# Query/key split stage: four staging buffers, two of which share bytes with the routing scratch, and token-list scatters issued in double-buffered groups

A Trainium2 kernel in raw Bass, reviewed for correctness before it was run.

## The reference

~~~python
import numpy as np
import jax
import jax.numpy as jnp
def _softmax(x, axis=-1):
    return jax.nn.softmax(x, axis=axis)
def _gelu(x):
    return jax.nn.gelu(x, approximate=True)
def _silu(x):
    return jax.nn.silu(x)
def _sigmoid(x):
    return jax.nn.sigmoid(x)
def _layernorm(x, axis=-1, eps=1e-05):
    m = jnp.mean(x, axis=axis, keepdims=True)
    v = jnp.var(x, axis=axis, keepdims=True)
    return (x - m) / jnp.sqrt(v + eps)
def _scatter_add(tgt, idx, src, axis=0):
    return tgt.at[idx].add(src)
def _segment_sum(src, seg, n):
    return jax.ops.segment_sum(src, seg, n)
kernel_name = 'mk_prb_d1_jaxref_r4_cf31a5'
def setup_inputs(seed: int=0):
    np.random.seed(seed)
    _w = jnp.asarray
    def _L0_attn_setup():
        import jax, jax.numpy as jnp
        import numpy as np
        NUM_HEADS = 16
        FOCUS_FACTOR = 1.6
        HEAD_REGION = {0: 0, 1: 1, 2: 2}
        def _region_multipliers(seq_len: int, num_heads: int, factor: float) -> jnp.ndarray:
            first_end = max(1, seq_len // 3)
            second_end = max(first_end + 1, 2 * seq_len // 3)
            pos = jnp.arange(seq_len)
            regions = [pos < first_end, (pos >= first_end) & (pos < second_end), pos >= second_end]
            mult = np.ones((num_heads, seq_len), dtype=np.float32)
            mult = jnp.asarray(mult)
            for h, r in HEAD_REGION.items():
                if h < num_heads:
                    mult = mult.at[h].set(1.0 + (factor - 1.0) * regions[r].astype(jnp.float32))
            return mult
        key = jax.random.key(seed)
        k1, k2, k3, k4, k5 = jax.random.split(key, 5)
        B, S, D = (2, 512, 256)
        return {'hidden_states': jax.random.normal(k1, (B, S, D), dtype=jnp.float32), 'c_attn_w': jax.random.normal(k2, (D, 3 * D), dtype=jnp.float32) * 0.02, 'c_attn_b': jax.random.normal(k3, (3 * D,), dtype=jnp.float32) * 0.02, 'c_proj_w': jax.random.normal(k4, (D, D), dtype=jnp.float32) * 0.02, 'c_proj_b': jax.random.normal(k5, (D,), dtype=jnp.float32) * 0.02}
    _L0_attn_in = _L0_attn_setup()
    def _L0_ffn_setup():
        import jax, jax.numpy as jnp
        import numpy as np
        HID, FFN, E, K = (256, 1024, 8, 2)
        CAP_FACTOR = 1.25
        key = jax.random.key(seed)
        k1, k2, k3, k4 = jax.random.split(key, 4)
        B, T = (4, 512)
        x = jax.random.normal(k1, (B, T, HID), dtype=jnp.float32)
        router_w = jax.random.normal(k2, (E, HID), dtype=jnp.float32) * 0.02
        w1 = jax.random.normal(k3, (E, HID, FFN), dtype=jnp.float32) * 0.02
        w2 = jax.random.normal(k4, (E, FFN, HID), dtype=jnp.float32) * 0.02
        return {'x': x, 'router_w': router_w, 'w1': w1, 'w2': w2}
    _L0_ffn_in = _L0_ffn_setup()
    _d = {'L0_attn_hidden_states': _L0_attn_in['hidden_states'], 'L0_attn_c_attn_w': _L0_attn_in['c_attn_w'], 'L0_attn_c_attn_b': _L0_attn_in['c_attn_b'], 'L0_attn_c_proj_w': _L0_attn_in['c_proj_w'], 'L0_attn_c_proj_b': _L0_attn_in['c_proj_b'], 'L0_ffn_router_w': _L0_ffn_in['router_w'], 'L0_ffn_w1': _L0_ffn_in['w1'], 'L0_ffn_w2': _L0_ffn_in['w2']}
    _x0 = _d['L0_attn_hidden_states']
    _d['L0_attn_hidden_states'] = jax.random.normal(jax.random.fold_in(jax.random.key(seed), 1), (1, 4096, 256), dtype=_x0.dtype)
    del _x0
    return _d
def reference(L0_attn_hidden_states, L0_attn_c_attn_w, L0_attn_c_attn_b, L0_attn_c_proj_w, L0_attn_c_proj_b, L0_ffn_router_w, L0_ffn_w1, L0_ffn_w2):
    def _L0_attn_ref(hidden_states, c_attn_w, c_attn_b, c_proj_w, c_proj_b):
        import jax, jax.numpy as jnp
        import numpy as np
        NUM_HEADS = 16
        FOCUS_FACTOR = 1.6
        HEAD_REGION = {0: 0, 1: 1, 2: 2}
        def _region_multipliers(seq_len: int, num_heads: int, factor: float) -> jnp.ndarray:
            first_end = max(1, seq_len // 3)
            second_end = max(first_end + 1, 2 * seq_len // 3)
            pos = jnp.arange(seq_len)
            regions = [pos < first_end, (pos >= first_end) & (pos < second_end), pos >= second_end]
            mult = np.ones((num_heads, seq_len), dtype=np.float32)
            mult = jnp.asarray(mult)
            for h, r in HEAD_REGION.items():
                if h < num_heads:
                    mult = mult.at[h].set(1.0 + (factor - 1.0) * regions[r].astype(jnp.float32))
            return mult
        B, S, D = hidden_states.shape
        H = NUM_HEADS
        hd = D // H
        qkv = hidden_states @ c_attn_w + c_attn_b
        q, k, v = jnp.split(qkv, 3, axis=-1)
        def _reshape(x):
            return x.reshape(B, S, H, hd).transpose(0, 2, 1, 3)
        q, k, v = (_reshape(q), _reshape(k), _reshape(v))
        scores = jnp.einsum('bhqd,bhkd->bhqk', q, k) / jnp.sqrt(jnp.float32(hd))
        causal = jnp.tril(jnp.ones((S, S), dtype=bool))
        mask_value = jnp.finfo(scores.dtype).min
        scores = jnp.where(causal[None, None], scores, mask_value)
        attn = jax.nn.softmax(scores, axis=-1)
        mult = _region_multipliers(S, H, FOCUS_FACTOR)
        scaled = attn * mult[None, :, None, :]
        scaled = scaled / jnp.sum(scaled, axis=-1, keepdims=True)
        div_heads = jnp.zeros((H,), dtype=bool)
        for h in HEAD_REGION:
            if h < H:
                div_heads = div_heads.at[h].set(True)
        attn = jnp.where(div_heads[None, :, None, None], scaled, attn)
        out = jnp.einsum('bhqk,bhkd->bhqd', attn, v)
        out = out.transpose(0, 2, 1, 3).reshape(B, S, D)
        out = out @ c_proj_w + c_proj_b
        return out
    def _L0_ffn_ref(x, router_w, w1, w2):
        import jax, jax.numpy as jnp
        import numpy as np
        HID, FFN, E, K = (256, 1024, 8, 2)
        CAP_FACTOR = 1.25
        B, T, H = x.shape
        N = B * T
        x_flat = x.reshape(N, H)
        C = max(1, int(CAP_FACTOR * N / E * K))
        logits = x_flat @ router_w.T
        probs = jax.nn.softmax(logits, axis=-1)
        top_v, top_i = jax.lax.top_k(probs, K)
        top_v = top_v / jnp.sum(top_v, axis=-1, keepdims=True)
        out = jnp.zeros_like(x_flat)
        for k in range(K):
            eid = top_i[:, k]
            gate = top_v[:, k]
            onehot = jax.nn.one_hot(eid, E, dtype=jnp.int32)
            pos = jnp.take_along_axis(jnp.cumsum(onehot, axis=0), eid[:, None], axis=1)[:, 0] - 1
            keep = pos < C
            slot = jnp.where(keep, eid * C + pos, E * C)
            buf = jnp.zeros((E * C + 1, H), dtype=x.dtype).at[slot].add(x_flat * keep[:, None].astype(x.dtype))
            expert_in = buf[:E * C].reshape(E, C, H)
            h = jax.nn.gelu(jnp.einsum('ech,ehf->ecf', expert_in, w1), approximate=False)
            y = jnp.einsum('ecf,efh->ech', h, w2)
            tok = y.reshape(E * C, H)[jnp.minimum(slot, E * C - 1)]
            out = out + tok * (gate * keep.astype(x.dtype))[:, None]
        return out.reshape(B, T, H)
    x = L0_attn_hidden_states
    xn = _layernorm(x, axis=-1)
    x = x + _L0_attn_ref(xn, L0_attn_c_attn_w, L0_attn_c_attn_b, L0_attn_c_proj_w, L0_attn_c_proj_b) + _L0_ffn_ref(xn, L0_ffn_router_w, L0_ffn_w1, L0_ffn_w2)
    return x
_drawn_inputs = setup_inputs
def setup_inputs(seed=0):
    import zlib
    import numpy as np
    out = dict(_drawn_inputs(seed))
    spreads = {}
    factors = {'L0_attn_c_attn_w': 8.0,
     'L0_attn_c_attn_b': 7.628,
     'L0_attn_c_proj_w': 6.965,
     'L0_attn_c_proj_b': 12.15,
     'L0_ffn_router_w': 3.443,
     'L0_ffn_w1': 3.074,
     'L0_ffn_w2': 2.993}
    for name, (base, spread) in spreads.items():
        noise = np.random.default_rng([zlib.crc32(name.encode()), seed]).standard_normal(out[name].shape)
        drawn = base * np.exp(spread * noise) if base else spread * noise
        out[name] = jnp.asarray(drawn.astype(out[name].dtype))
    for name, factor in factors.items():
        out[name] = (out[name] * factor).astype(out[name].dtype)
    return out
~~~

## The kernel before

This version passed the check below.

Parts that the change does not touch are left out, as marked.

~~~python
import numpy as np
import concourse.bass as bass
from concourse import mybir
P = 128
F32 = mybir.dt.float32
BF16 = mybir.dt.bfloat16
I32 = mybir.dt.int32
ALU = mybir.AluOpType
ACT = mybir.ActivationFunctionType
AX = mybir.AxisListType.X
S, D, H, HD = 4096, 256, 16, 16
E, F, CAP = 8, 1024, 1280
TOPK = 2
NT = S // P
CH = 512
NCH = S // CH
KD = D // P
KF = F // P
VW = HD + 1
NB = 71
JG = 20
NEG = -1.0e37
FAR = float(1 << 20)
EPS = 1e-5
SPLIT = 3
PAIRS = 6
AUG = PAIRS * HD + SPLIT
QUADS = [(qt, b) for qt in range(NCH - 1, -1, -1) for b in range(qt + 1)]
NQ = len(QUADS)
HALF = NT // 2
TILES_LATE = [(i, c) for c in range(NCH - 1, -1, -1) for i in range(max(4 * c, HALF), NT)]
TILES_EARLY = [(i, c) for c in range(NCH // 2 - 1, -1, -1) for i in range(4 * c, HALF)]
NTL = len(TILES_LATE) + len(TILES_EARLY)
LATE_OVER = NQ - 6
START = 1
CREDIT = 2
RING = 3
# ... lines 38 to 42 left out
def spread():
    COST, NORMALIZE, FINISH = 64, 700, 1200
# ... lines 45 to 62 left out
AHEAD, BESIDE, EARLY_OVER, LATE_OVER = spread()
STREAM = TILES_EARLY[AHEAD:] + TILES_LATE + TILES_EARLY[:AHEAD]
LATE_AT, AHEAD_AT = len(TILES_EARLY) - AHEAD, NTL - AHEAD
FIRST_TILES = TILES_LATE + TILES_EARLY[:AHEAD]
# ... lines 67 to 94 left out
def build(nc, x, w_attn, b_attn, b_qk, w_proj, b_proj, w_router, w1, w2, consts, out):
# ... lines 96 to 98 left out
    with ctx:
        def sb(name, shape, dt=F32, scope=ctx):
            return scope.enter_context(nc.sbuf_tensor(name, shape, dt))
        fresh = []
        def sem(name):
            fresh.append(ctx.enter_context(nc.semaphore(name)))
# ... lines 105 to 109 left out
        def pool_dma_sems(name, n=2):
            return [ctx.enter_context(nc.semaphore(f"{name}{j}")) for j in range(n)]
        def sems(name, n=2):
            return [sem(f"{name}{j}") for j in range(n)]
        x_rows = x.rearrange("a s d -> (a s) d")
        out_rows = out.rearrange("a s d -> (a s) d")
        xn_dram = nc.dram_tensor("xn_scratch", [S, D], F32, kind="Internal").ap()
        qk_dram = nc.dram_tensor("qk_scratch", [2, SPLIT, D, S], BF16, kind="Internal").ap()
        list_dram = nc.dram_tensor("list_scratch", [NB * P, 1], F32, kind="Internal").ap()
        y_dram = nc.dram_tensor("y_scratch", [NB * P, D], F32, kind="Internal").ap()
        cst = sb("cst", [P, CW])
        def con(name):
            a, w = at[name]
            return cst[:, a:a + w]
# ... lines 124 to 162 left out
        def stage_tokens():
            scope = ExitStack()
            with scope:
# ... lines 166 to 169 left out
                psT = [scope.enter_context(nc.psum_tensor(f"psT{j}", [P, KD, CH], F32)) for j in range(2)]
                psV = scope.enter_context(nc.psum_tensor("psV", [P, 4, CH], F32))
# ... lines 172 to 181 left out
                def _(sp):
# ... lines 183 to 186 left out
                    with sp.Fori(0, NCH // 2) as i:
                        for j in (0, 1):
                            sp.wait_ge(xn_ready[j], START + 4 * i)
                            sp.dma_start(x_st[j], x_blocks[bass.ds(2 * i + j, 1)].rearrange("c p b d -> (c p) b d")).then_inc(x_loaded[j], 16)
                            sp.dma_start(w1_sb[:, :, bass.ds(2 * i + j, 1), :].rearrange("p k e f -> p (k e) f"),
                                         w1_dram[bass.ds(2 * i + j, 1)].rearrange("e p k f -> (e p) k f")).then_inc(w1_loaded, 16)
                    sp.dma_start(wqk[:], w_attn[:, 0:2 * D].rearrange("(k p) n -> p k n", p=P)).then_inc(s_const, 16)
                    sp.dma_start(bqk[:], b_qk).then_inc(s_const, 16)
# ... lines 195 to 197 left out
                def _(pool):
# ... lines 199 to 202 left out
                    with pool.Fori(0, NCH // 2) as i:
                        for j in (0, 1):
                            pool.wait_ge(xT_ready[j], START + 2 * i + 2)
                            pool.tensor_copy(xT_all[:, bass.ds(2 * i + j, 1), :].rearrange("p c x -> p (c x)"),
                                             xT_st[j].rearrange("p k s -> p (k s)")).then_inc(xT_kept[j], 1)
                def chunks(eng, first, both, last):
                    first()
                    with eng.Fori(0, NCH // 2 - 1) as i:
# ... lines 211 to 215 left out
                def _(dve):
                    dve.wait_ge(s_const, START + 64)
                    dve.tensor_copy(identb[:], ident).then_inc(s_vec0, 1)
                    dve.tensor_copy(maskT[:], con("maskT")).then_inc(s_vec0, 1)
                    dve.tensor_copy(maskS[:], con("maskS")).then_inc(s_vec0, 1)
                    def normalize(n, i, j):
                        dve.wait_ge(x_loaded[j], START + 16 * i + 16)
# ... lines 223 to 232 left out
                        for b in range(4):
                            dve.tensor_scalar(xn_st[j][:, b, :], x_st[j][:, b, :], mv[j][:, b, 0:1],
                                              rstd[j][:, b:b + 1], ALU.subtract, ALU.mult).then_inc(xn_ready[j], 1)
                    def keep_turned(n, i, j):
                        dve.wait_ge(xT_in_psum[j], START + i + 1)
# ... lines 238 to 240 left out
                    def keep_values(n, i, j):
                        dve.wait_ge(v_in_psum, START + n + 1)
                        for b in range(4):
                            dve.tensor_tensor(v_all[:, :, bass.ds(4 * n + b, 1), 0:HD].rearrange("p h b d -> p h (b d)"),
                                              psV[:, b, 0:D].rearrange("p (h d) -> p h d", h=H),
                                              bv[:].rearrange("p (h d) -> p h d", h=H), ALU.add)
                        dve.tensor_copy(logits[:, bass.ds(4 * n, 4), :], psV[:, :, D:D + E]).then_inc(v_out, 1)
                    def both(n, i, j):
                        keep_turned(n, i, j)
# ... lines 250 to 256 left out
                def _(act):
                    act.wait_ge(s_pool0, START + 3)
                    def normalize(n, i, j):
# ... lines 260 to 262 left out
                        act.wait_ge(xn_ready[j], START + 4 * i + 4)
                        act.dma_start(xn_blocks[bass.ds(n, 1)].rearrange("c p b d -> (c p) b d"), xn_st[j]).then_inc(xn_stored[j], 16)
                    def keep_turned(n, i, j):
                        act.wait_ge(xT_in_psum[j], START + i + 1)
                        act.wait_ge(xT_kept[j], START + i)
                        act.wait_ge(v_in_psum, START + 2 * i)
                        act.copy(xT_st[j][:, 0, :], psT[j][:, 0, :]).then_inc(xT_ready[j], 1)
                    def both(n, i, j):
                        keep_turned(n, i, j)
                        normalize(n + 1, i + j, 1 - j)
                    chunks(act, lambda: normalize(0, 0, 0), both, keep_turned)
                    for j in (0, 1):
                        act.wait_ge(xn_stored[j], START + 16 * (NCH // 2))
                @block.tensor
                def _(pe):
# ... lines 278 to 291 left out
                                                start=(k == 0), stop=(k == KD - 1))
                        ins.then_inc(v_in_psum, 1)
                    def both(n, i, j):
                        values(n, i, j)
                        turn(n + 1, i + j, 1 - j)
                    chunks(pe, lambda: turn(0, 0, 0), both, values)
        def stage_queries():
            scope = ExitStack()
            with scope:
                t_st = [sb(f"t_st{q}", [P, CH], scope=scope) for q in range(2)]
                r_both = sb("r_both", [P, 2 * CH], scope=scope)
                r_st = [r_both[:, q * CH:(q + 1) * CH] for q in range(2)]
                s_st = [sb(f"s_st{q}", [P, SPLIT, CH], BF16, scope=scope) for q in range(2)]
                big = TOPK * NT * E
                onehot = sb("onehot", [P, TOPK, NT, E], scope=scope)
                tmp = sb("tmp", [P, TOPK, NT, E], scope=scope)
                cnt = sb("cnt", [P, TOPK, E, NT], scope=scope)
                inc = sb("inc", [P, TOPK, E, NT], scope=scope)
                m1 = sb("m1", [P, NT], scope=scope)
                m2 = sb("m2", [P, NT], scope=scope)
                fst = sb("fst", [P, NT], scope=scope)
                e2 = sb("e2", [P, NT], scope=scope)
                pos = sb("pos", [P, TOPK, NT], scope=scope)
                keep = sb("keep", [P, TOPK, NT], scope=scope)
                tot = sb("tot", [P, TOPK, E], scope=scope)
                nsum = sb("nsum", [P, E], scope=scope)
                nblk = sb("nblk", [P, E], scope=scope)
                endb = sb("endb", [P, E], scope=scope)
                base = sb("base", [P, TOPK, E], scope=scope)
                blk = r_both[:, 0:NB * E].rearrange("p (b e) -> p b e", e=E)
                eidf = sb("eidf", [P, NB], scope=scope)
                zero = sb("zero", [NB, P], scope=scope)
                sidx = [sb(f"sidx{k}", [P, 1], I32, scope=scope) for k in range(TOPK)]
                stok = [sb(f"stok{k}", [P, 1], scope=scope) for k in range(TOPK)]
                psQ = [scope.enter_context(nc.psum_tensor(f"psQ{q}", [P, CH], F32)) for q in range(2)]
                psR = [scope.enter_context(nc.psum_tensor(f"psR{q}", [P, TOPK, NT, E], F32)) for q in range(2)]
                q_in_psum, t_ready, s1_ready = sems("q_in_psum"), sems("t_ready"), sems("s1_ready")
                r_ready, s2_ready, s3_ready, q_stored = sems("r_ready"), sems("s2_ready"), sems("s3_ready"), sems("q_stored")
                counted, gap_ready, e2_ready = sem("counted"), sem("gap_ready"), sem("e2_ready")
                ONEHOT_LINKS = 11
                slots_ready, zero_ready, listed = sem("slots_ready"), sem("zero_ready"), pool_dma_sems("listed")
                idx_ready, route = sem("idx_ready"), sem("route")
                list_zeroed = sem("list_zeroed")
                units = [(fc, fc % 2, fc // 2) for fc in range(4)]
                block = scope.enter_context(nc.Block())
                @block.sync
                def _(sp):
                    for e in range(E // 2):
                        sp.dma_start(w2_sb[:, e], w2_dram[e]).then_inc(w2_loaded, 16)
                    sp.wait_ge(zero_ready, START + 1)
                    sp.dma_start(list_dram.rearrange("(b p) o -> b (p o)", p=P), zero[:]).then_inc(list_zeroed, 16)
                    with sp.Fori(0, NCH // 2) as m:
                        for i in (2 * m, 2 * m + 1):
                            for fc, q, r in units:
                                sp.wait_ge(s3_ready[q], START + 2 * i + r + 1)
                                dst = qk_dram[fc // 2, :, (fc % 2) * P:(fc % 2 + 1) * P, bass.ds(i * CH, CH)]
                                sp.dma_start(dst.rearrange("c p s -> p c s"), s_st[q][:]).then_inc(q_stored[q], 16)
                        sp.dma_start(w2_sb[:, bass.ds(E // 2 + m, 1)].rearrange("p e k d -> p (e k) d"),
                                     w2_dram[bass.ds(E // 2 + m, 1)].rearrange("e p k d -> (e p) k d")).then_inc(w2_loaded, 16)
                    for q in range(2):
                        sp.wait_ge(q_stored[q], START + 16 * 2 * NCH)
                @block.gpsimd
                def _(pool):
                    start_counts(pool)
                    pool.memset(zero[:], 0.0).then_inc(zero_ready, 1)
                    pool.wait_ge(list_zeroed, START + 16)
                    pool.wait_ge(slots_ready, START + 2)
                    def scatter(i, first=False):
                        for k in range(TOPK):
                            if not first:
                                pool.wait_ge(listed[k], 16 * i)
                            pool.tensor_copy(sidx[k][:], slot_out[:, k, bass.ds(i, 1)]).then_inc(idx_ready, 1)
                            pool.tensor_copy(stok[k][:], con("tok")[:, bass.ds(i, 1)]).then_inc(idx_ready, 1)
                            wait_apart(pool, "pool", idx_ready, START + 4 * i + 2 * k + 2)
                            pool.indirect_dma_start(out=list_dram, out_offset=bass.IndirectOffsetOnAxis(ap=sidx[k][:, 0:1], axis=0),
                                                    in_=stok[k][:], in_offset=None, bounds_check=NB * P - 1,
                                                    oob_is_err=False).then_inc(listed[k], 16)
                    scatter(0, first=True)
                    with pool.Fori(1, NT) as i:
                        scatter(i)
                    for k in range(TOPK):
                        pool.wait_ge(listed[k], 16 * NT)
                @block.scalar
                def _(act):
                    act.wait_ge(s_const, START + 128)
                    act.mul(bqk4[:, 0:2], bqk[:, 0:2], 0.25)
                    act.copy(bqk4[:, 2:4], bqk[:, 2:4]).then_inc(s_vec0, 1)
                    act.wait_ge(s_vec0, START + 4)
                    act.wait_ge(gap_ready, START + 1)
                    act.activation(e2[:], e2[:], ACT.Exp).then_inc(e2_ready, 1)
                    with act.Fori(0, NCH) as i:
                        for fc, q, r in units:
                            act.wait_ge(q_in_psum[q], START + 2 * i + r + 1)
                            act.wait_ge(r_ready[q], START + 2 * i + r)
                            act.activation(t_st[q][:], psQ[q][:], ACT.Identity, bias=bqk4[:, fc:fc + 1],
                                           scale=0.25 if fc < 2 else 1.0).then_inc(t_ready[q], 1)
                            act.wait_ge(t_ready[q], START + 2 * i + r + 1)
                            act.wait_ge(q_stored[q], START + 32 * i + 16 * r)
                            act.copy(s_st[q][:, 0, :], t_st[q][:]).then_inc(s1_ready[q], 1)
                @block.vector
                def _(dve):
                    n = [0]
                    def link(ins):
                        n[0] += 1
                        ins.then_inc(route, 1)
                        dve.wait_ge(route, START + n[0])
                    def wide(a, shape):
                        return a.to_broadcast(shape)
                    eid = con("eid")
                    SH = [P, NT, E]
                    lg = logits[:]
                    for k, m in ((0, m1), (1, m2)):
                        link(dve.tensor_reduce(m[:], lg, AX, ALU.max))
                        link(dve.tensor_tensor(tmp[:, 0], lg, wide(m[:].unsqueeze(2), SH), ALU.is_equal))
                        link(dve.tensor_tensor(tmp[:, 0], tmp[:, 0], wide(eid.unsqueeze(1), SH), ALU.mult))
                        link(dve.tensor_reduce(fst[:], tmp[:, 0], AX, ALU.min))
                        link(dve.tensor_tensor(onehot[:, k], wide(eid.unsqueeze(1), SH), wide(fst[:].unsqueeze(2), SH), ALU.is_equal))
                        if k == 0:
                            link(dve.scalar_tensor_tensor(out=tmp[:, 1], in0=onehot[:, 0], scalar=-3.0e38, in1=lg,
                                                          op0=ALU.mult, op1=ALU.add))
                            lg = tmp[:, 1]
                    dve.tensor_tensor(e2[:], m2[:], m1[:], ALU.subtract).then_inc(gap_ready, 1)
                    assert n[0] == ONEHOT_LINKS
                    dve.wait_ge(e2_ready, START + 1)
                    link(dve.tensor_scalar(m1[:], e2[:], 1.0, None, ALU.add))
                    link(dve.reciprocal(gates[:, 0], m1[:]))
                    link(dve.tensor_tensor(gates[:, 1], e2[:], gates[:, 0], ALU.mult))
                    dve.wait_ge(counted, START + 2)
                    link(dve.tensor_copy(cnt[:].rearrange("p k e b -> p k b e"), psR[1][:]))
                    f = "p k e b -> p (k e b)"
                    link(dve.tensor_tensor_scan(inc[:].rearrange(f), con("scan"), cnt[:].rearrange(f), 0.0, ALU.mult, ALU.add))
                    link(dve.tensor_scalar(tot[:], inc[:, :, :, NT - 1], float(CAP), None, ALU.min))
                    link(dve.tensor_tensor(inc[:], inc[:], cnt[:], ALU.subtract))
                    for k in range(TOPK):
                        link(dve.tensor_tensor(tmp[:, k], inc[:, k].rearrange("p e b -> p b e"), psR[0][:, k], ALU.add))
                        link(dve.tensor_tensor(tmp[:, k], tmp[:, k], onehot[:, k], ALU.mult))
                        link(dve.tensor_reduce(pos[:, k], tmp[:, k], AX, ALU.add))
                    link(dve.tensor_tensor(nsum[:], tot[:, 0], tot[:, 1], ALU.add))
                    link(dve.tensor_tensor(tmp[:].rearrange("p k b e -> p (k b e)")[:, 0:E * JG].rearrange("p (e j) -> p e j", e=E),
                                           wide(nsum[:].unsqueeze(2), [P, E, JG]), wide(con("grid").unsqueeze(1), [P, E, JG]), ALU.is_gt))
                    link(dve.tensor_reduce(nblk[:], tmp[:].rearrange("p k b e -> p (k b e)")[:, 0:E * JG].rearrange("p (e j) -> p e j", e=E),
                                           AX, ALU.add))
                    link(dve.tensor_tensor_scan(endb[:], ones[:, 0:E], nblk[:], 0.0, ALU.mult, ALU.add))
                    link(dve.tensor_tensor(base[:, 0], endb[:], nblk[:], ALU.subtract))
                    link(dve.tensor_scalar(base[:, 0], base[:, 0], float(P), None, ALU.mult))
                    link(dve.tensor_tensor(base[:, 1], base[:, 0], tot[:, 0], ALU.add))
                    link(dve.tensor_scalar(keep[:], pos[:], float(CAP), None, ALU.is_lt))
                    for k in range(TOPK):
                        link(dve.tensor_tensor(tmp[:, k], onehot[:, k], wide(base[:, k].unsqueeze(1), SH), ALU.mult))
                        link(dve.tensor_reduce(m1[:], tmp[:, k], AX, ALU.add))
                        link(dve.tensor_tensor(pos[:, k], pos[:, k], m1[:], ALU.add))
                    link(dve.tensor_tensor(gates[:], gates[:], keep[:], ALU.mult))
                    link(dve.tensor_tensor(pos[:], pos[:], keep[:], ALU.mult))
                    dve.tensor_copy(slot_in[:], pos[:]).then_inc(slots_ready, 1)
                    link(dve.tensor_scalar(keep[:], keep[:], -FAR, FAR, ALU.mult, ALU.add))
                    link(dve.tensor_tensor(pos[:], pos[:], keep[:], ALU.add))
                    dve.tensor_copy(slot_out[:], pos[:]).then_inc(slots_ready, 1)
                    link(dve.tensor_tensor(blk, wide(endb[:].unsqueeze(1), [P, NB, E]), wide(con("block").unsqueeze(2), [P, NB, E]), ALU.is_le))
                    link(dve.tensor_reduce(eidf[:], blk, AX, ALU.add))
                    link(dve.tensor_scalar(eidf[:], eidf[:], float(E - 1), None, ALU.min))
                    link(dve.tensor_copy(expert_of[:], eidf[:]))
                    dve.wait_ge(s_pool0, START + 3)
                    for h in range(3):
                        dve.tensor_tensor(v_all[:, h], v_all[:, h],
                                          wide(con("mult")[:, h * NT:(h + 1) * NT].unsqueeze(2), [P, NT, VW]), ALU.mult)
                    with dve.Fori(0, NCH) as i:
                        for fc, q, r in units:
                            dve.wait_ge(s1_ready[q], START + 2 * i + r + 1)
                            dve.tensor_tensor(r_st[q], t_st[q][:], s_st[q][:, 0, :], ALU.subtract).then_inc(r_ready[q], 1)
                            dve.wait_ge(r_ready[q], START + 2 * i + r + 1)
                            dve.tensor_copy(s_st[q][:, 1, :], r_st[q]).then_inc(s2_ready[q], 1)
                            dve.wait_ge(s2_ready[q], START + 2 * i + r + 1)
                            dve.tensor_tensor(s_st[q][:, 2, :], r_st[q], s_st[q][:, 1, :], ALU.subtract).then_inc(s3_ready[q], 1)
                @block.tensor
                def _(pe):
                    pe.wait_ge(s_const, START + 128)
                    def count():
                        pe.wait_ge(route, START + ONEHOT_LINKS)
                        rows = onehot[:].rearrange("p k b e -> p (k b e)")
                        pe.matmul(psR[0][:].rearrange("p k b e -> p (k b e)"), con("tri"), rows, start=True, stop=True).then_inc(counted, 1)
                        pe.matmul(psR[1][:].rearrange("p k b e -> p (k b e)"), ones[:], rows, start=True, stop=True).then_inc(counted, 1)
                    count()
                    with pe.Fori(0, NCH) as i:
                        for fc, q, r in units:
                            pe.wait_ge(t_ready[q], START + 2 * i + r)
                            for k in range(KD):
# ... lines 478 to 480 left out
        def stage_experts():
            scope = ExitStack()
            with scope:
# ... lines 484 to 491 left out
                psX = scope.enter_context(nc.psum_tensor("psX", [P, CH], F32))
                psH = [scope.enter_context(nc.psum_tensor(f"psH{j}", [P, KF, P], F32)) for j in range(2)]
                psY = [scope.enter_context(nc.psum_tensor(f"psY{j}", [P, CH], F32)) for j in range(2)]
# ... lines 495 to 500 left out
                NI = (NB - 1) // 2
                @block.sync
                def _(sp):
                    sp.dma_start(listed_rows[:], list_dram.rearrange("(b p) o -> b (p o)", p=P)).then_inc(list_loaded, 16)
                    with sp.Fori(0, NI) as i:
                        for j in (0, 1):
                            sp.wait_ge(y_ready, START + 2 * i + j + 1)
                            sp.dma_start(y_dram[bass.ds((2 * i + j) * P, P), :], y_sb[j]).then_inc(y_stored[j], 16)
                    sp.wait_ge(y_ready, START + NB)
                    sp.dma_start(y_dram[(NB - 1) * P:NB * P, :], y_sb[0]).then_inc(y_stored[0], 16)
                    sp.wait_ge(y_stored[0], START + 16 * NI + 16)
                    sp.wait_ge(y_stored[1], START + 16 * NI)
                @block.gpsimd
                def _(pool):
                    start_counts(pool)
                    pool.wait_ge(tokens_ready, START + 1)
                    def gather(i, j, first=False):
                        if not first:
                            pool.wait_ge(x_turned, START + 2 * i - 1 + j)
                            pool.wait_ge(gathered[j], 16 * i)
                        pool.tensor_copy(gidx[j][:], tokens[:, bass.ds(2 * i + j, 1)]).then_inc(gidx_ready[j], 1)
                        wait_apart(pool, "pool", gidx_ready[j], START + i + 1)
                        pool.indirect_dma_start(out=xg[j][:], out_offset=None, in_=xn_dram,
                                                in_offset=bass.IndirectOffsetOnAxis(ap=gidx[j][:, 0:1], axis=0),
                                                bounds_check=S - 1, oob_is_err=False).then_inc(gathered[j], 16)
                    gather(0, 0, first=True)
                    gather(0, 1, first=True)
# ... lines 528 to 532 left out
                def _(dve):
                    def w1_copy(n, j, first=False):
                        expert = dve.value_load(expert_of[0:1, bass.ds(n, 1)], min_val=0, max_val=E - 1)
                        if not first:
                            dve.wait_ge(h_in_psum, START + n - 1)
                        dve.tensor_copy(w1_now[j][:], w1_sb[:, :, bass.ds(expert, 1), :].rearrange("p k e f -> p k (e f)")).then_inc(w1_ready, 1)
                    def x_copy(n, j, first=False):
                        dve.wait_ge(x_turned, START + n + 1)
                        if not first:
# ... lines 542 to 546 left out
                    dve.wait_ge(list_turned, START + 1)
                    dve.tensor_copy(tokens[:], psX[:, 0:NB]).then_inc(tokens_ready, 1)
                    x_copy(0, 0, first=True)
                    x_copy(1, 1, first=True)
# ... lines 551 to 557 left out
                def _(act):
# ... lines 559 to 562 left out
                    def y_copy(n, i, j):
                        act.wait_ge(y_in_psum, START + n + 1 + CREDIT)
                        act.wait_ge(y_stored[j], START + 16 * i)
                        act.copy(y_sb[j], psY[j][:, 0:D]).then_inc(y_ready, 1)
                    gelu(0, 0)
                    with act.Fori(0, NI) as i:
# ... lines 569 to 573 left out
                def _(pe):
                    pe.sem_inc(y_in_psum, CREDIT)
                    pe.wait_ge(list_loaded, START + 16)
                    pe.transpose(psX[:, 0:NB], listed_rows[:], ident[0:NB, 0:NB]).then_inc(list_turned, 1)
                    pe.wait_ge(tokens_ready, START + 1)
                    def turn_x(n, i, j):
# ... lines 580 to 583 left out
                        ins.then_inc(x_turned, 1)
                    def first(n, j, start=False):
                        pe.wait_ge(xgT_ready, START + n + 1)
                        pe.wait_ge(w1_ready, START + n + 1)
# ... lines 588 to 624 left out
        def stage_attend(attn, side):
            scope = ExitStack()
            with scope:
# ... lines 628 to 639 left out
                psS = scope.enter_context(nc.psum_tensor("psS", [P, RING, CH], F32))
                psM = scope.enter_context(nc.psum_tensor("psM", [P, RING, CH], F32))
                psO = scope.enter_context(nc.psum_tensor("psO", [P, CH], F32))
                psN = scope.enter_context(nc.psum_tensor("psN", [P, CH], F32))
# ... lines 644 to 658 left out
                SIDE_STEPS = 9
                M_LINKS = 5
                FIRST_LOAD, LOAD = 16 * 2 * SPLIT, 16 * 2 * SPLIT * 4
                TURN_EARLY, TURN_LATE = EARLY_OVER + 2, LATE_OVER + 2
                assert 3 <= TURN_EARLY < TURN_LATE < NQ - 1 and QUADS[TURN_EARLY + 2][0] > NCH // 2
                block = scope.enter_context(nc.Block())
                def heads(eng, step):
                    NI = H // 2 - 1
# ... lines 667 to 690 left out
                NU = first_unit[NQ]
# ... lines 692 to 694 left out
                def _(sp):
# ... lines 696 to 712 left out
                    negm(0, 0, late=True)
                    def step(h, j, i, last=False):
                        for part in range(4):
                            if part == 0:
# ... lines 717 to 725 left out
                def _(pool):
# ... lines 727 to 735 left out
                    def side_sum(n):
# ... lines 737 to 741 left out
                        cols = bass.ds(n, 1)
                        pool.dma_start(xr[:], x_rows[bass.ds(n * P, P), :]).then_inc(xr_here, 16)
                        for k in range(TOPK):
                            after(pool.tensor_copy(yidx[k][:], slot_in[:, k, cols]))
                            after(pool.tensor_copy(ygate[k][:], gates[:, k, cols]))
                            pool.indirect_dma_start(out=yg[k][:], out_offset=None, in_=y_dram,
                                                    in_offset=bass.IndirectOffsetOnAxis(ap=yidx[k][:, 0:1], axis=0),
                                                    bounds_check=NB * P - 1, oob_is_err=False).then_inc(y_here, 16)
                        wait_apart(pool, "pool", xr_here, 16 * n + 16)
                        after(pool.tensor_tensor(xr[:], xr[:], bp[:], ALU.add))
# ... lines 752 to 756 left out
                        assert at_step[0] == SIDE_STEPS
                    def step(h, j, i, last=False):
                        side_sum(2 * h)
                        side_sum(2 * h + 1)
                        if not last:
                            pool.wait_ge(pv_done, START + NQ * h + NQ + CREDIT)
                            pool.tensor_copy(vh[j][:, :, 0:VW], v_all[:, bass.ds(h + 2, 1)].rearrange("p h b d -> p (h b) d")).then_inc(v_ready, 1)
                    heads(pool, step)
                @block.vector
                def _(dve):
# ... lines 767 to 791 left out
                    def keep_negm(n):
                        dve.wait_ge(negm_turned, START + n + 1)
                        dve.wait_ge(negm_loaded, START + 16 * SPLIT * n)
                        dve.tensor_copy(mT[:], psMT).then_inc(negm_copied, 1)
                    def normalize(h, u, part):
                        qt = QUADS[u][0]
                        q = NCH * h + NCH - 1 - qt
                        if part == 0:
                            dve.wait_ge(o_turned, START + q + 1 + CREDIT)
                            dve.wait_ge(normed, START + q)
                            groups = psN[:].rearrange("p (b g d) -> p b d g", b=4, g=4)
                            dve.tensor_reduce(osum[:], groups[:, :, 0:VW, :], AX, ALU.add).then_inc(o_summed, 1)
                        if part == 1:
                            dve.wait_ge(o_summed, START + q + 1)
                            dve.reciprocal(rden[:], osum[:, :, HD:VW]).then_inc(recip, 1)
                        if part == 2:
                            dve.wait_ge(recip, START + q + 1)
                            dve.tensor_tensor(attn[:, 4 * qt:4 * qt + 4, bass.ds(h * HD, HD)], osum[:, :, 0:HD],
                                              rden[:].to_broadcast([P, 4, HD]), ALU.mult).then_inc(normed, 1)
                    for t, at_tile in enumerate(FIRST_TILES):
                        tile(t, t, at_tile)
# ... lines 813 to 842 left out
                def _(act):
# ... lines 844 to 851 left out
                    def o_copy(h, u):
                        q = NCH * h + NCH - 1 - QUADS[u][0]
                        act.wait_ge(pv_done, START + NQ * h + u + 1 + CREDIT)
                        act.wait_ge(o_turned, START + q + 1)
                        act.copy(oT[(NCH - 1 - QUADS[u][0]) % 2][:], psO[:]).then_inc(o_copied, 1)
                    def step(h, j, g, i):
                        for u in range(NQ):
# ... lines 859 to 865 left out
                def _(pe):
# ... lines 867 to 895 left out
                    def products(h, j, u):
                        qt, b = QUADS[u]
                        pe.wait_ge(exp_done, START + NU * h + first_unit[u + 1] + RING)
                        if b == 0:
                            pe.wait_ge(o_copied, START + NCH * h + NCH - 1 - qt)
                        for g in range(4):
                            m, col, w = places(u)[g]
# ... lines 903 to 905 left out
                        ins.then_inc(pv_done, 1)
                    def turn(h, u, maxima=None):
                        qt = QUADS[u][0]
                        q = NCH * h + NCH - 1 - qt
# ... lines 910 to 924 left out
                    def step(h, j, g, i):
                        maxima = None
                        turned = NCH * h
                        for u in range(NQ):
                            tiles = tiles_of(u, g)
                            for n in range(4):
# ... lines 931 to 934 left out
                                if u == 0 and n == 0:
                                    pe.wait_ge(negm_loaded, START + 16 * SPLIT * (2 * h + 1))
                                    pe.wait_ge(v_ready, START + h + 1)
                                if QUADS[u] == (NCH // 2 - 1, 0) and n == 0:
                                    pe.wait_ge(negm_loaded, START + 16 * SPLIT * (2 * h + 2))
                                scores(h, j, u, n)
                            last, before_last = back(h, j, u, 1), back(h, j, u, 2)
# ... lines 942 to 957 left out
        def stage_output(attn, side):
            scope = ExitStack()
            with scope:
# ... lines 961 to 963 left out
                psA = [scope.enter_context(nc.psum_tensor(f"psA{j}", [P, CH], F32)) for j in range(2)]
                psP = [scope.enter_context(nc.psum_tensor(f"psP{j}", [P, CH], F32)) for j in range(2)]
# ... lines 966 to 969 left out
                NI = NT // 2
                @block.sync
                def _(sp):
                    with sp.Fori(0, NI) as i:
                        for j in (0, 1):
                            sp.wait_ge(res_ready[j], START + i + 1)
                            sp.dma_start(out_rows[bass.ds((2 * i + j) * P, P), :], res[j][:]).then_inc(res_stored[j], 16)
                    for j in (0, 1):
                        sp.wait_ge(res_stored[j], START + 16 * NI)
                @block.gpsimd
                def _(pool):
                    start_counts(pool)
                    with pool.Fori(0, NI) as i:
                        for j in (0, 1):
                            pool.wait_ge(a_turned[j], START + i)
                            pool.tensor_copy(at_st[j][:], attn[:, bass.ds(2 * i + j, 1), :].rearrange("p b d -> p (b d)")).then_inc(staged[j], 1)
                @block.scalar
                def _(act):
                    with act.Fori(0, NI) as i:
                        for j in (0, 1):
                            act.wait_ge(a_turned[j], START + i + 1)
                            act.wait_ge(projected[j], START + i)
                            act.copy(aT[j][:], psA[j][:, 0:D].rearrange("p (k t) -> p k t", k=KD)).then_inc(aT_ready[j], 1)
                @block.vector
                def _(dve):
                    with dve.Fori(0, NI) as i:
                        for j in (0, 1):
                            dve.wait_ge(projected[j], START + i + 1)
                            dve.wait_ge(res_stored[j], START + 16 * i)
                            dve.tensor_tensor(res[j][:], psP[j][:, 0:D], side[:, bass.ds(2 * i + j, 1), :].rearrange("p b d -> p (b d)"),
                                              ALU.add).then_inc(res_ready[j], 1)
                @block.tensor
                def _(pe):
# ... lines 1003 to 1030 left out
def kernel(L0_attn_hidden_states, L0_attn_c_attn_w, L0_attn_c_attn_b, L0_attn_c_proj_w, L0_attn_c_proj_b,
# ... lines 1032 to 1041 left out
    args = [nc.dram_tensor(n, a.shape, mybir.dt.from_np(a.dtype), kind="ExternalInput").ap() for n, a in arrays.items()]
    out = nc.dram_tensor("out", (1, S, D), F32, kind="ExternalOutput").ap()
# ... lines 1044 to 1047 left out
~~~

## The change

The change loosens two serial chains in `stage_queries`. Each of the four q/k feature chunks gets its own bf16 staging buffer and store semaphore, so a chunk waits only for its own store of the previous trip; two of the buffers reuse the bytes of `tmp`, `cnt` and `inc`, which are dead once routing ends, and a new semaphore `routed` marks that point. On the GpSimd side, slot indices and token numbers are copied four tiles at a time into two alternating buffers. Eight indirect scatters are then issued per group, so the queue drains once per group and no longer once per scatter.

~~~diff
--- before.py
+++ after.py
@@ -300,14 +300,17 @@
             with scope:
                 t_st = [sb(f"t_st{q}", [P, CH], scope=scope) for q in range(2)]
                 r_both = sb("r_both", [P, 2 * CH], scope=scope)
                 r_st = [r_both[:, q * CH:(q + 1) * CH] for q in range(2)]
-                s_st = [sb(f"s_st{q}", [P, SPLIT, CH], BF16, scope=scope) for q in range(2)]
                 big = TOPK * NT * E
                 onehot = sb("onehot", [P, TOPK, NT, E], scope=scope)
-                tmp = sb("tmp", [P, TOPK, NT, E], scope=scope)
-                cnt = sb("cnt", [P, TOPK, E, NT], scope=scope)
-                inc = sb("inc", [P, TOPK, E, NT], scope=scope)
+                work = sb("work", [P, 3, big], scope=scope)
+                tmp = work[:, 0].rearrange("p (k b e) -> p k b e", k=TOPK, b=NT)
+                cnt = work[:, 1].rearrange("p (k e b) -> p k e b", k=TOPK, e=E)
+                inc = work[:, 2].rearrange("p (k e b) -> p k e b", k=TOPK, e=E)
+                late_parts = work[:].bitcast(BF16).rearrange("p a x -> p (a x)").rearrange("p (u c s) -> p u c s", u=2, c=SPLIT)
+                assert 3 * big * 2 == 2 * SPLIT * CH
+                s_st = [sb(f"s_st{u}", [P, SPLIT, CH], BF16, scope=scope)[:] for u in range(2)] + [late_parts[:, u] for u in range(2)]
                 m1 = sb("m1", [P, NT], scope=scope)
                 m2 = sb("m2", [P, NT], scope=scope)
                 fst = sb("fst", [P, NT], scope=scope)
                 e2 = sb("e2", [P, NT], scope=scope)
@@ -320,18 +323,19 @@
                 base = sb("base", [P, TOPK, E], scope=scope)
                 blk = r_both[:, 0:NB * E].rearrange("p (b e) -> p b e", e=E)
                 eidf = sb("eidf", [P, NB], scope=scope)
                 zero = sb("zero", [NB, P], scope=scope)
-                sidx = [sb(f"sidx{k}", [P, 1], I32, scope=scope) for k in range(TOPK)]
-                stok = [sb(f"stok{k}", [P, 1], scope=scope) for k in range(TOPK)]
+                GROUP = 4
+                sidx = [sb(f"sidx{j}", [P, TOPK, GROUP], I32, scope=scope) for j in range(2)]
+                stok = [sb(f"stok{j}", [P, GROUP], scope=scope) for j in range(2)]
                 psQ = [scope.enter_context(nc.psum_tensor(f"psQ{q}", [P, CH], F32)) for q in range(2)]
                 psR = [scope.enter_context(nc.psum_tensor(f"psR{q}", [P, TOPK, NT, E], F32)) for q in range(2)]
                 q_in_psum, t_ready, s1_ready = sems("q_in_psum"), sems("t_ready"), sems("s1_ready")
-                r_ready, s2_ready, s3_ready, q_stored = sems("r_ready"), sems("s2_ready"), sems("s3_ready"), sems("q_stored")
+                r_ready, s2_ready, s3_ready, q_stored = sems("r_ready"), sems("s2_ready"), sems("s3_ready"), sems("q_stored", 4)
                 counted, gap_ready, e2_ready = sem("counted"), sem("gap_ready"), sem("e2_ready")
                 ONEHOT_LINKS = 11
                 slots_ready, zero_ready, listed = sem("slots_ready"), sem("zero_ready"), pool_dma_sems("listed")
-                idx_ready, route = sem("idx_ready"), sem("route")
+                idx_ready, route, routed = sem("idx_ready"), sem("route"), sem("routed")
                 list_zeroed = sem("list_zeroed")
                 units = [(fc, fc % 2, fc // 2) for fc in range(4)]
                 block = scope.enter_context(nc.Block())
                 @block.sync
@@ -344,51 +348,56 @@
                         for i in (2 * m, 2 * m + 1):
                             for fc, q, r in units:
                                 sp.wait_ge(s3_ready[q], START + 2 * i + r + 1)
                                 dst = qk_dram[fc // 2, :, (fc % 2) * P:(fc % 2 + 1) * P, bass.ds(i * CH, CH)]
-                                sp.dma_start(dst.rearrange("c p s -> p c s"), s_st[q][:]).then_inc(q_stored[q], 16)
+                                sp.dma_start(dst.rearrange("c p s -> p c s"), s_st[fc]).then_inc(q_stored[fc], 16)
                         sp.dma_start(w2_sb[:, bass.ds(E // 2 + m, 1)].rearrange("p e k d -> p (e k) d"),
                                      w2_dram[bass.ds(E // 2 + m, 1)].rearrange("e p k d -> (e p) k d")).then_inc(w2_loaded, 16)
-                    for q in range(2):
-                        sp.wait_ge(q_stored[q], START + 16 * 2 * NCH)
+                    for fc in range(4):
+                        sp.wait_ge(q_stored[fc], START + 16 * NCH)
                 @block.gpsimd
                 def _(pool):
                     start_counts(pool)
                     pool.memset(zero[:], 0.0).then_inc(zero_ready, 1)
                     pool.wait_ge(list_zeroed, START + 16)
                     pool.wait_ge(slots_ready, START + 2)
-                    def scatter(i, first=False):
+                    def scatter(i, j, first=False):
+                        g = 2 * i + j
+                        if not first:
+                            pool.wait_ge(listed[j], 16 * TOPK * GROUP * i)
+                        pool.tensor_copy(sidx[j][:], slot_out[:, :, bass.ds(GROUP * g, GROUP)]).then_inc(idx_ready, 1)
+                        pool.tensor_copy(stok[j][:], con("tok")[:, bass.ds(GROUP * g, GROUP)]).then_inc(idx_ready, 1)
+                        wait_apart(pool, "pool", idx_ready, START + 2 * g + 2)
                         for k in range(TOPK):
-                            if not first:
-                                pool.wait_ge(listed[k], 16 * i)
-                            pool.tensor_copy(sidx[k][:], slot_out[:, k, bass.ds(i, 1)]).then_inc(idx_ready, 1)
-                            pool.tensor_copy(stok[k][:], con("tok")[:, bass.ds(i, 1)]).then_inc(idx_ready, 1)
-                            wait_apart(pool, "pool", idx_ready, START + 4 * i + 2 * k + 2)
-                            pool.indirect_dma_start(out=list_dram, out_offset=bass.IndirectOffsetOnAxis(ap=sidx[k][:, 0:1], axis=0),
-                                                    in_=stok[k][:], in_offset=None, bounds_check=NB * P - 1,
-                                                    oob_is_err=False).then_inc(listed[k], 16)
-                    scatter(0, first=True)
-                    with pool.Fori(1, NT) as i:
-                        scatter(i)
-                    for k in range(TOPK):
-                        pool.wait_ge(listed[k], 16 * NT)
+                            for b in range(GROUP):
+                                pool.indirect_dma_start(out=list_dram, out_offset=bass.IndirectOffsetOnAxis(ap=sidx[j][:, k, b:b + 1], axis=0),
+                                                        in_=stok[j][:, b:b + 1], in_offset=None, bounds_check=NB * P - 1,
+                                                        oob_is_err=False).then_inc(listed[j], 16)
+                    scatter(0, 0, first=True)
+                    scatter(0, 1, first=True)
+                    with pool.Fori(1, NT // GROUP // 2) as i:
+                        scatter(i, 0)
+                        scatter(i, 1)
+                    for j in (0, 1):
+                        pool.wait_ge(listed[j], 16 * TOPK * NT // 2)
                 @block.scalar
                 def _(act):
                     act.wait_ge(s_const, START + 128)
                     act.mul(bqk4[:, 0:2], bqk[:, 0:2], 0.25)
                     act.copy(bqk4[:, 2:4], bqk[:, 2:4]).then_inc(s_vec0, 1)
                     act.wait_ge(s_vec0, START + 4)
                     act.wait_ge(gap_ready, START + 1)
                     act.activation(e2[:], e2[:], ACT.Exp).then_inc(e2_ready, 1)
+                    act.wait_ge(routed, START + 1)
                     with act.Fori(0, NCH) as i:
                         for fc, q, r in units:
                             act.wait_ge(q_in_psum[q], START + 2 * i + r + 1)
                             act.wait_ge(r_ready[q], START + 2 * i + r)
                             act.activation(t_st[q][:], psQ[q][:], ACT.Identity, bias=bqk4[:, fc:fc + 1],
                                            scale=0.25 if fc < 2 else 1.0).then_inc(t_ready[q], 1)
                             act.wait_ge(t_ready[q], START + 2 * i + r + 1)
-                            act.wait_ge(q_stored[q], START + 32 * i + 16 * r)
-                            act.copy(s_st[q][:, 0, :], t_st[q][:]).then_inc(s1_ready[q], 1)
+                            act.wait_ge(q_stored[fc], START + 16 * i)
+                            act.copy(s_st[fc][:, 0, :], t_st[q][:]).then_inc(s1_ready[q], 1)
                 @block.vector
                 def _(dve):
                     n = [0]
                     def link(ins):
@@ -416,21 +425,21 @@
                     link(dve.tensor_scalar(m1[:], e2[:], 1.0, None, ALU.add))
                     link(dve.reciprocal(gates[:, 0], m1[:]))
                     link(dve.tensor_tensor(gates[:, 1], e2[:], gates[:, 0], ALU.mult))
                     dve.wait_ge(counted, START + 2)
-                    link(dve.tensor_copy(cnt[:].rearrange("p k e b -> p k b e"), psR[1][:]))
+                    link(dve.tensor_copy(cnt.rearrange("p k e b -> p k b e"), psR[1][:]))
                     f = "p k e b -> p (k e b)"
-                    link(dve.tensor_tensor_scan(inc[:].rearrange(f), con("scan"), cnt[:].rearrange(f), 0.0, ALU.mult, ALU.add))
+                    link(dve.tensor_tensor_scan(inc.rearrange(f), con("scan"), cnt.rearrange(f), 0.0, ALU.mult, ALU.add))
                     link(dve.tensor_scalar(tot[:], inc[:, :, :, NT - 1], float(CAP), None, ALU.min))
-                    link(dve.tensor_tensor(inc[:], inc[:], cnt[:], ALU.subtract))
+                    link(dve.tensor_tensor(inc, inc, cnt, ALU.subtract))
                     for k in range(TOPK):
                         link(dve.tensor_tensor(tmp[:, k], inc[:, k].rearrange("p e b -> p b e"), psR[0][:, k], ALU.add))
                         link(dve.tensor_tensor(tmp[:, k], tmp[:, k], onehot[:, k], ALU.mult))
                         link(dve.tensor_reduce(pos[:, k], tmp[:, k], AX, ALU.add))
                     link(dve.tensor_tensor(nsum[:], tot[:, 0], tot[:, 1], ALU.add))
-                    link(dve.tensor_tensor(tmp[:].rearrange("p k b e -> p (k b e)")[:, 0:E * JG].rearrange("p (e j) -> p e j", e=E),
+                    link(dve.tensor_tensor(tmp.rearrange("p k b e -> p (k b e)")[:, 0:E * JG].rearrange("p (e j) -> p e j", e=E),
                                            wide(nsum[:].unsqueeze(2), [P, E, JG]), wide(con("grid").unsqueeze(1), [P, E, JG]), ALU.is_gt))
-                    link(dve.tensor_reduce(nblk[:], tmp[:].rearrange("p k b e -> p (k b e)")[:, 0:E * JG].rearrange("p (e j) -> p e j", e=E),
+                    link(dve.tensor_reduce(nblk[:], tmp.rearrange("p k b e -> p (k b e)")[:, 0:E * JG].rearrange("p (e j) -> p e j", e=E),
                                            AX, ALU.add))
                     link(dve.tensor_tensor_scan(endb[:], ones[:, 0:E], nblk[:], 0.0, ALU.mult, ALU.add))
                     link(dve.tensor_tensor(base[:, 0], endb[:], nblk[:], ALU.subtract))
                     link(dve.tensor_scalar(base[:, 0], base[:, 0], float(P), None, ALU.mult))
@@ -448,21 +457,21 @@
                     dve.tensor_copy(slot_out[:], pos[:]).then_inc(slots_ready, 1)
                     link(dve.tensor_tensor(blk, wide(endb[:].unsqueeze(1), [P, NB, E]), wide(con("block").unsqueeze(2), [P, NB, E]), ALU.is_le))
                     link(dve.tensor_reduce(eidf[:], blk, AX, ALU.add))
                     link(dve.tensor_scalar(eidf[:], eidf[:], float(E - 1), None, ALU.min))
-                    link(dve.tensor_copy(expert_of[:], eidf[:]))
+                    dve.tensor_copy(expert_of[:], eidf[:]).then_inc(routed, 1)
                     dve.wait_ge(s_pool0, START + 3)
                     for h in range(3):
                         dve.tensor_tensor(v_all[:, h], v_all[:, h],
                                           wide(con("mult")[:, h * NT:(h + 1) * NT].unsqueeze(2), [P, NT, VW]), ALU.mult)
                     with dve.Fori(0, NCH) as i:
                         for fc, q, r in units:
                             dve.wait_ge(s1_ready[q], START + 2 * i + r + 1)
-                            dve.tensor_tensor(r_st[q], t_st[q][:], s_st[q][:, 0, :], ALU.subtract).then_inc(r_ready[q], 1)
+                            dve.tensor_tensor(r_st[q], t_st[q][:], s_st[fc][:, 0, :], ALU.subtract).then_inc(r_ready[q], 1)
                             dve.wait_ge(r_ready[q], START + 2 * i + r + 1)
-                            dve.tensor_copy(s_st[q][:, 1, :], r_st[q]).then_inc(s2_ready[q], 1)
+                            dve.tensor_copy(s_st[fc][:, 1, :], r_st[q]).then_inc(s2_ready[q], 1)
                             dve.wait_ge(s2_ready[q], START + 2 * i + r + 1)
-                            dve.tensor_tensor(s_st[q][:, 2, :], r_st[q], s_st[q][:, 1, :], ALU.subtract).then_inc(s3_ready[q], 1)
+                            dve.tensor_tensor(s_st[fc][:, 2, :], r_st[q], s_st[fc][:, 1, :], ALU.subtract).then_inc(s3_ready[q], 1)
                 @block.tensor
                 def _(pe):
                     pe.wait_ge(s_const, START + 128)
                     def count():
~~~

## The check

The check is the build for the chip, then a run in the instruction-level simulator with its race detector on. The run must end, and the outputs must be finite and agree with the reference within bounds. The ways it can end:

A. it passes
B. a data race: two accesses to the same memory (SBUF, PSUM or DRAM) that nothing orders, a PSUM bank conflict among them
C. a semaphore race: a wait that different increments can meet, or an increment or clear that is not ordered with a wait and can change what the wait sees
D. deadlock or hang: instructions wait on each other for ever, whether the build finds the cycle, the simulator stops, or the run times out
E. NaN or inf turns up in an output or on the way
F. wrong values: finite, but they differ from the reference by more than the check allows
G. a read of memory that was never written or still holds another tile's data, or an access out of bounds
H. the build refuses the kernel: no space, an operand or instruction that the hardware rules do not allow, or a check of the builder such as low-precision accumulation
I. the chip stops the program with an error

## The review, before the run

**Aliased scratch `work`.** `big` is 2·32·8 = 512, so `work` holds 3·512 fp32 = 6144 bytes per partition. Seen as bf16 that is 3072 elements, or two buffers of 3·512, which is what the assert states. The DVE routing chain is the old user and ACT is the first new writer, through `act.copy(s_st[fc][:, 0, :], ...)`.
- ACT passes `act.wait_ge(routed, START + 1)` before its loop. `routed` is raised by the `expert_of` copy.
- The last use of `tmp` (the reduce into `m1`) is a `link`, so DVE has waited for it long before that copy.
- PE reads `onehot`, which is not aliased.
- No cycle: routing needs only `e2_ready` and `counted`, and both come before the new wait.

**Dropped link on `expert_of`.** Its reader is in the next stage. The three `v_all` multiplies already cross the block end with no semaphore, so the block end orders such writes. `eidf` is not rewritten.

**`s_st[fc]` and `q_stored[fc]`.** One store per chunk per trip adds 16.
- ACT at trip i waits for `START + 16 * i`, which is every store issued so far on that semaphore. Only one is in flight, because the next store sits behind `s1_ready` and `s3_ready` of the same trip.
- The final wait `START + 16 * NCH` matches 8 stores.
- DVE rewrites parts 1 and 2 only after `s1_ready`, which follows ACT's store wait.
- SP's wait on `s3_ready[q]`, `START + 2 * i + r + 1`, still counts two units per trip.

**`r_st[q]`: least trusted.** It is still two buffers for four chunks. The old wait on `q_stored[q]` made the second use of `r_st[q]` follow the whole first unit. Now chunk 2's first subtract can be admitted without any store of chunk 0.
- The hazard is chunk 0's third DVE op reading `r_st[0]` against chunk 2's first op writing it, both on DVE.
- Between them DVE runs chunk 1 and waits on `r_ready[1]` and `s2_ready[1]`, raised by ops later than that read on the same FIFO engine.
- The passing version holds the same pattern: `slot_in` reads `pos`, a later op on `keep` is linked, then `pos` is written. Chunk 3 back to chunk 1, and the trip boundary, have a unit between them in the same way.

**`t_st[q]`, `psQ[q]`.** The waits on `r_ready[q]` and `t_ready[q]` are unchanged and still cover the reuse. `blk` overlays `r_both`, but its reduce is linked before the loop.

**Scatter counts.** A group is TOPK·GROUP = 8 DMAs, or 128. `listed[j] >= 128 * i` equals all increments issued on that semaphore. The Trainium skill page on DMA warns that partial counts from several DMAs in flight are ambiguous; here each wait asks for the full total.
- Four groups per j give 512 = `16 * TOPK * NT // 2`.
- `idx_ready` rises by 2 per group, and the wait is `START + 2 * g + 2` with g = 2i + j.
- `sidx[j]` and `stok[j]` are overwritten only after all eight reads of them finish.
- Groups 0 and 1 need no wait. Fori(1, 4) covers g = 2..7, so tiles 0..31 are each scattered once.

**Concurrent writes to `list_dram`.** Up to 16 scatters can overlap. Slots are unique, and dropped tokens fall outside `bounds_check`. The old version already had k = 0 and k = 1 in flight unordered. The zero fill is ordered by `list_zeroed`.

**Shapes and build.** `slot_out[:, :, ds]` is [P, 2, 4] and matches `sidx[j]`. Index and data operands are still [P, 1]. SBUF use grows by tens of bytes at most. Three semaphores are added. The width-changing `bitcast(BF16)` on a contiguous view is the remaining build risk.

**Numerics and first writes.** The arithmetic is unchanged. Every part of each staging buffer is written before its store.

Chances: A 0.85, B 0.05, C 0.02, D 0.01, E 0.005, F 0.015, G 0.01, H 0.035, I 0.005.
Forecast: A

## The result

The version passed the check.

## Which parts matter

Each of these was run through the same check:

- the change without its part at lines 348 to 373 (from `sp.dma_start(dst.rearrange("c p s -> p c s"), s_st[q][:]).then_inc(q_s`) of the kernel before: was refused by the build ("AssertionError: tensor_copy free size mismatch: AP[0] has 8 elements per partition, AP[1] has 1 elements per partition /   line 1030, in build: stage_queries() /   line 357, in stage_queries: @block.gpsimd")
- the change without its part at lines 452 to 464 (from `link(dve.tensor_copy(expert_of[:], eidf[:]))`) of the kernel before: deadlocked ("DeadlockException: Deadlock detected! / simulate(): machine quiescent with 27 timeline(s) still parked — deadlock: /   core 0 I-1077: parked on SemWait { wait: SyncWait { sync_type: semaphore, id: 132, ant_name: Some("s1_ready0"), wait_mode: sem_ge_reg, wait_value: None, wait_reg: Some("DVE_tmp_1074") }, receive_overhead_ns: 7 }")

## Why

**Bytes shared with the routing scratch.** `work` holds 3·512 fp32 values, 6144 bytes per partition. Viewed as bf16 that is 3072 elements, and `assert 3 * big * 2 == 2 * SPLIT * CH` gives 3072 on both sides. `late_parts[:, 0]` covers all of `tmp` and half of `cnt`; `late_parts[:, 1]` covers the rest.

ACT first writes there at fc = 2, trip 0. Two things order that write after routing. The explicit one is `act.wait_ge(routed, START + 1)`, raised by the `expert_of` copy, which follows the last linked use of the scratch. The second is already in the loop. For fc = 2 (q = 0, r = 1), `act.wait_ge(r_ready[q], START + 2 * i + r)` needs a DVE subtract that DVE issues only after its routing code; fc = 3 has the same through `r_ready[1]`.

By that reading, dropping the `routed` wait and its increment together would leave the shared bytes ordered (not run). The pair also orders the `expert_of` copy, which no longer has a `link`: DVE's first `s1_ready` wait comes after ACT has seen `routed`.

**The run without the DVE part.** In code order, ACT's `act.wait_ge(routed, START + 1)` stands before its loop, ahead of every `act.copy` that raises `s1_ready`. DVE's loop begins with `dve.wait_ge(s1_ready[q], ...)`, after the `expert_of` copy. With that part left out the copy raises `route`, and nothing raises `routed`. ACT waits for an increment that does not exist and DVE waits for ACT; the message shows DVE's side, "s1_ready0". ACT's side is read from the code.

**Store semaphores.** Each `q_stored[fc]` gains 16 per trip, and `act.wait_ge(q_stored[fc], START + 16 * i)` asks for every store issued so far on it. DVE writes parts 1 and 2 after `s1_ready`, hence after the same wait. The end wait `START + 16 * NCH` equals eight stores. Had SP kept incrementing `q_stored[q]`, no store would raise `q_stored[2]`, and ACT's wait on it in trip 1 could never be met (not run).

**`r_st[q]`.** There are still two buffers for four chunks, and the old wait on a store of the same q no longer separates their uses. Chunk 0's third DVE operation reads `r_st[0]`; chunk 2's first writes it. Between them the same engine runs chunk 1 and waits for `r_ready[1]` and `s2_ready[1]`, raised by later operations on that engine. The race detector reported nothing.

**Scatter groups.** A group adds 8·16 = 128 to `listed[j]`. The reuse wait `16 * TOPK * GROUP * i` is 128·i, the full total, so all eight reads of `sidx[j]` and `stok[j]` are over before the next copies. `Fori(1, 4)` with two calls covers g = 2 to 7; the two first calls cover 0 and 1. The end wait is 512, four groups. A wait of `16 * i` would let the copies overwrite indices still being read (not run).

The other left-out run mixed the old scatter and the old store lines with the new buffers. The build stopped at a copy of 1 element into a destination of 8: "AP[0] has 8 elements per partition, AP[1] has 1 elements per partition". It shows that the buffer shapes and the scatter body belong together, and says nothing about the counts or the stores.

**Not settled.** No run removes the `routed` wait, shortens a `listed` wait or changes the `r_st` reuse alone. The body of `wait_apart` is left out above.

## On a chip

The simulator pass does not show how the chip treats up to sixteen overlapping scatters of 4-byte rows into `list_dram`. The Trainium skill page "DMA: Bandwidth & Descriptors" says that transfers below 512 bytes are done as read-modify-write, and does not say whether neighbouring small rows from different DMAs are safe. Nothing shown settles that for this kernel, and the version before also had small scatters in flight together.

## The review in hindsight

The forecast was right. The deciding step was counting each wait against all increments issued on its semaphore: `q_stored[fc]` at 16 per trip, `listed[j]` at 128 per group, and 512 at the end. For `r_st[q]`, the place it trusted least, it noticed that the old store wait had gone and looked for what still stood between the read and the next write.

One point is incomplete, without effect on the result. For the shared scratch the review rests on `act.wait_ge(routed, START + 1)` alone. The line `act.wait_ge(r_ready[q], START + 2 * i + r)` already holds ACT's first write at fc = 2 and fc = 3 behind DVE's first subtract for that q, which follows the routing code. Likewise, for `expert_of` it relies on the block end, while DVE's first `s1_ready` wait already follows ACT's wait on `routed`.

Its remaining build doubt, the `bitcast(BF16)` view, is closed by the pass.

## What to carry to other kernels

When dead scratch is reused as a staging buffer, find the first new write and list every wait on the path to it; one wait inside the loop may already give the order. When a new semaphore is added, check that both the wait and the increment are there: the run that kept the wait and lost the increment deadlocked. When transfers are batched on one semaphore, make each reuse wait ask for the full total issued so far, since the Trainium skill page on DMA says that intermediate values do not tell which bytes have landed. When a store wait is split per buffer, look again at any other buffer that the old wait also protected.
